# A change to a kernel

A Trainium2 kernel in raw Bass. Each change is traced through the code before it is run; then its result is given, and at the end why.

## The inputs

The reference program's inputs, by name, type and shape:

~~~text
x: float32 [12500, 64]
src: int32 [412500]
dst: int32 [412500]
edge_attr_64: float32 [412500, 64]
L1_gnn_u: float32 [1, 64]
L1_gnn_w1a: float32 [128, 64]
L1_gnn_b1a: float32 [64]
L1_gnn_w1b: float32 [64, 64]
L1_gnn_b1b: float32 [64]
L1_gnn_w2a: float32 [128, 64]
L1_gnn_b2a: float32 [64]
L1_gnn_w2b: float32 [64, 64]
L1_gnn_b2b: float32 [64]
~~~

## The kernel

This version passes the check below. Parts that the changes do not touch are left out, as marked.

~~~python
from contextlib import ExitStack
import concourse.bass as bass
from concourse import mybir
P = 128
TILE = 128
TILES = 8
RING = 4
WINDOW = 64
SPAN = 7
TPS = 18
WIDE = 96
GATHERED = 196
LAG = 3
BY_VECTOR = (3, 8, 13)
CHUNK = 7
# ... lines 16 to 23 left out
AX = mybir.AxisListType
RMAX = bass.bass_isa.ReduceOp.max
def gnn_kernel(nc, x, src, dst, src_c, dst_c, attr, w1a, b1a, w1b, b1b, w2a, b2a, w2b, b2b, out):
    n_nodes, D = out.shape
    NT = x.shape[0] // P
    NCH = NT // CHUNK
    NG = attr.shape[0]
    CW = CHUNK * P
    RW = CHUNK * D
    BANK = 512
    COLS = NT * P + WINDOW
# ... lines 35 to 40 left out
    NS = NC // TPS
    KEYS = SPAN * NT
    HK = KEYS // 2
# ... lines 44 to 48 left out
    with ExitStack() as ctx:
        def sb(name, shape, dt=F32):
            return ctx.enter_context(nc.sbuf_tensor(name, shape, dt))
        def sem(name):
            return ctx.enter_context(nc.semaphore(name))
        tables = [nc.dram_tensor(f"table{k}", [NT * P, D], F32).ap() for k in range(3)]
        psum = ctx.enter_context(nc.psum_tensor("psum", [P, 8 * BANK], F32))
        def bank(b, width=BANK):
            return psum[:, b * BANK:b * BANK + width]
# ... lines 58 to 62 left out
        ring = sb("ring", [P, RING, TILES, D])
# ... lines 64 to 82 left out
        x_rows = sb("x_rows", [P, NT, D])
        rows = sb("rows", [P, NT, D])
        arena = sb("arena", [P, COLS])
# ... lines 86 to 94 stand in the diff
        def in_thirds(n, partitions=P):
            used[0] += n
            assert used[0] <= NT * 3 * D // 2
            return thirds_f[0:partitions, used[0] - n:used[0]]
        src_i = in_thirds(NG * TILES).bitcast(I32)
        dst_t = in_thirds(NC)
# ... lines 101 to 116 stand in the diff
            return arena[:, at_[0] - n:at_[0]]
        dst_i = scratch(NG * TILES).bitcast(I32)
# ... lines 119 to 123 left out
        assert at_[0] <= COLS
        last, minus_first = span_all[:, 0:NG], span_all[:, NG:2 * NG]
# ... lines 126 to 138 stand in the diff
        src_loaded = sem("src_loaded")
        src_narrowed = sem("src_narrowed")
        weights_loaded = sem("weights_loaded")
        pool_consts = sem("pool_consts")
        consts = sem("consts")
# ... lines 144 to 151 stand in the diff
        firsts_spread = sem("firsts_spread")
        limits_reduced = sem("limits_reduced")
        src_c_loaded = sem("src_c_loaded")
        dst_c_loaded = sem("dst_c_loaded")
        x_again = sem("x_again")
        late_consts = sem("late_consts")
        split_step = [sem(f"split_step{k}") for k in range(2)]
        sweep_done = [sem(f"sweep_done{k}") for k in range(3)]
# ... lines 160 to 173 left out
        summed = [sem(f"summed{k}") for k in range(3)]
        attr_loaded = [sem(f"attr_loaded{r}") for r in range(RING)]
# ... lines 176 to 199 stand in the diff
                for r in range(RING):
                    body(n * RING + r, n, r)
            for r in range(NG % RING):
                body(NG // RING * RING + r, NG // RING, r)
        def over_chunks(eng, body):
# ... lines 205 to 210 stand in the diff
            before = eng.value_load(plan[0:1, bass.ds(g, 1), 2:3], min_val=0,
                                    max_val=NG * (n_nodes // WINDOW + 1))
            return first, count, before
        def tile_copied(eng, k, s, t):
            if t < 0:
                s, t = s - 1, t + TPS
            if t in BY_VECTOR:
                eng.wait_ge(copied_v[k], s * len(BY_VECTOR) + BY_VECTOR.index(t) + 2)
            else:
                eng.wait_ge(copied_a[k], s * len(ACT_TILES) + ACT_TILES.index(t) + 2)
        def sums_before(s):
            return s * 3 - 2 if not isinstance(s, int) or s > 1 else s + 1
# ... lines 223 to 245 left out
        def chunk_of(dram, c):
            return dram.rearrange("(c t p) d -> c p t d", p=P, t=CHUNK)[bass.ds(c, 1)]\
                .rearrange("c p t d -> (c p) t d")
        def rows_at(buffer, c):
            return buffer[:, bass.ds(c * CHUNK, CHUNK), :]
        def flat(buffer):
            return buffer[:].rearrange("p t d -> p (t d)")
        block = ctx.enter_context(nc.Block())
        @block.sync
        def _(sp):
            sp.dma_start(dst_i, dst).then_inc(dst_loaded, 16)
            sp.dma_start(x_rows[:], tiled(x)).then_inc(x_loaded, 16)
            sp.dma_start(dst_t.bitcast(I32), dst_c).then_inc(dst_c_loaded, 16)
            sp.dma_start(src_t, src_c).then_inc(src_c_loaded, 16)
            sp.dma_start(src_i, src).then_inc(src_loaded, 16)
# ... lines 261 to 285 stand in the diff
                    .then_inc(attr_loaded[r], 16)
# ... lines 287 to 295 stand in the diff
            if REST:
                sp.dma_start(out[FULL * P:n_nodes, :], rows[0:REST, FULL, :]).then_inc(stored, 16)
            sp.wait_ge(stored, 16 * (whole + (FULL > whole * CHUNK) + (REST > 0)))
        @block.gpsimd
        def _(pool):
            nc.gpsimd.memset(ident[:], 0.0).then_inc(pool_consts, 1)
            nc.gpsimd.memset(flat(src_all)[:, NG * TILES:], 0).then_inc(pool_consts, 1)
# ... lines 303 to 319 left out
            for k in range(3):
                pool.wait_ge(table_stored[k], 16 if k == 0 else 16 * NCH)
                def gather(g, n, r):
                    pool.wait_ge(indices_staged[k], g + 1)
                    pool.nop(nofuse=True)
                    for j in range(TILES):
                        pool.indirect_dma_start(
                            ring[:, r, j, :], None, tables[k],
                            bass.IndirectOffsetOnAxis(ap=staged[:, r, j:j + 1], axis=0),
                        ).then_inc(gathered[k][r], 16)
                def gather_some():
                    with pool.Fori(0, GATHERED // RING) as n:
# ... lines 332 to 334 left out
                    either(pool, gather_some, lambda: over_groups(pool, gather))
                else:
# ... lines 337 to 346 stand in the diff
                nc.scalar.copy(staged[:].rearrange("p r t -> p (r t)"), flat(src_all)[:, 0:RING * TILES])\
                    .then_inc(indices_staged[k], RING)
                def body(g, n, r):
                    act.wait_ge(slot_free[k], g + 3)
                    act.nop(nofuse=True)
                    nc.scalar.copy(staged[:, r, :],
                                   flat(src_all)[:, bass.ds((g + RING) * TILES, TILES)])\
                        .then_inc(indices_staged[k], 1)
                    if k == 2:
                        act.wait_ge(msg_used, g + 1)
                        nc.scalar.activation(
                            msg[:, r % 2, :, 0:D], pre[:, r % 2, :].rearrange("p (t d) -> p t d", d=D),
                            ACT.Relu).then_inc(msg_ready, 1)
# ... lines 360 to 372 left out
                def supertile(s, b, n):
                    stage_keys(s + 1, 1 - b)
                    for t in range(TPS):
                        if t in ACT_TILES:
# ... lines 377 to 379 left out
                            nc.scalar.copy(slot_counts(b, t), tile_counts(t)).then_inc(copied_a[k], 1)
                        if t == 2 and not (isinstance(s, int) and s == 0):
# ... lines 382 to 384 left out
                def narrow():
                    act.wait_ge(split_step[k], 7)
                    act.wait_ge(table_stored[k], 16 if k == 0 else 16 * NCH)
# ... lines 388 to 390 left out
                    over_late_groups(act, lambda g, n, r: stage_indices(g, r))
                if k < 2:
# ... lines 393 to 442 stand in the diff
                first, count, before = group_plan(pe, g)
                with pe.Fori(0, count) as v:
                    pe.wait_ge(hit_built[k], before + v + 1)
                    pe.wait_ge(summed[k], before + v + 1)
                    pe.nop(nofuse=True)
                    for j in range(TILES):
# ... lines 449 to 458 stand in the diff
            pe.wait_ge(plan_c_step, 1)
            for q in range(TPS):
                mm = pe.transpose(psum[0:NS, q * P:(q + 1) * P], dst_t[:, q * NS:(q + 1) * NS], ident[:])
            mm.then_inc(tiles_turned, 1)
            pe.wait_ge(plan_c_step, 4)
            for q in range(0, TPS, 4):
                cols = min(4, TPS - q) * NS
# ... lines 466 to 471 stand in the diff
                    pe.wait_ge(gathered[k][r], GROUP_LANDED * (n + 1))
                    scatter(k, g, ring[:, r], D)
                def place_group(g, n, r, sums_done):
# ... lines 475 to 477 left out
                    pe.nop(nofuse=True)
                    for j in range(TILES):
                        mm = pe.matmul(bank(6, WINDOW)[0:D, :], ring[:, r, j, :], hit[:, j, :],
                                       start=(j == 0), stop=(j == TILES - 1))
                    mm.then_inc(scattered[k], 1)
# ... lines 483 to 488 left out
                def apply(s, b, a, z):
# ... lines 490 to 494 left out
                    for c in range(a, z):
                        mm = pe.matmul(bank(4 + b, 3 * D), weights[:, :, c],
                                       thirds[:, c].rearrange("p a d -> p (a d)"),
                                       start=(c == 0), stop=(c == NT - 1))
                    if z == NT:
                        mm.then_inc(applied[k], 1)
                def supertile(s, b, n):
                    static = isinstance(s, int)
                    for t in range(TPS):
# ... lines 504 to 508 left out
                        for a in range(2):
                            mm = pe.matmul(bank(t % 2 * 2 + a, HK), low_ring[:, slot, :],
                                           key_ring[:, slot, a * HK:(a + 1) * HK], start=True, stop=True)
                        mm.then_inc(counted[k], 1)
# ... lines 513 to 521 left out
                def narrow():
                    pe.wait_ge(split_step[k], 7)
                    over_supertiles(pe, supertile)
                    total = sums_before(NS)
                    apply(NS - 1, 1, 0, NT)
                    place_supertile(NS - 2, total)
# ... lines 528 to 562 stand in the diff
                pe.wait_ge(slot_free[2], g + 1)
                for j in range(TILES // 2):
                    mm = pe.matmul(bank(r % 2)[:, j * P:(j + 1) * P],
                                   attr_ring[:, r, j * TILE:(j + 1) * TILE], w_attr[:], start=True, stop=True)
                mm.then_inc(multiplied, 1)
                pe.wait_ge(msg_ready, g + 3)
# ... lines 569 to 637 stand in the diff
            nc.vector.tensor_reduce(windows, dst_3, AX.X, ALU.min).then_inc(plan_step, 1)
            dve.wait_ge(plan_step, 2)
            nc.vector.tensor_scalar(span[:, NG:2 * NG], windows, -1.0, None, ALU.mult).then_inc(plan_step, 1)
# ... lines 641 to 643 left out
            turned = psum[0:NS, 0:TPS * P].rearrange("p (q e) -> p q e", e=P)
            nc.vector.tensor_reduce(col_min[0:NS, :], turned, AX.X, ALU.min).then_inc(plan_c_step, 1)
            nc.vector.tensor_reduce(col_max[0:NS, :], turned, AX.X, ALU.max).then_inc(plan_c_step, 1)
# ... lines 647 to 654 left out
            nc.vector.tensor_reduce(limits[0:NS, 0, 0:1], col_max[0:NS, :], AX.X, ALU.max).then_inc(plan_c_step, 1)
            dve.wait_ge(pool_consts, 9)
            nc.vector.tensor_tensor(col_b[:, 0:TPS], mask[:], number[:, 0:TPS], ALU.mult).then_inc(plan_c_step, 1)
            dve.wait_ge(plan_c_step, 7)
            nc.vector.tensor_reduce(part_no[:], col_b[:, 0:TPS], AX.X, ALU.add).then_inc(plan_c_step, 1)
            dve.wait_ge(plan_c_step, 8)
            nc.vector.tensor_scalar(part_no[:], part_no[:], -float(SPAN), None, ALU.mult).then_inc(plan_c_step, 1)
            dve.wait_ge(plan_c_step, 9)
            nc.vector.tensor_tensor(part_no[:], part_no[:], tick_i[:], ALU.add).then_inc(plan_c_step, 1)
# ... lines 664 to 671 left out
            nc.vector.tensor_tensor(dst_t, dst_t, first_t, ALU.subtract).then_inc(plan_c_step, 1)
# ... lines 673 to 681 left out
            nc.vector.scalar_tensor_tensor(out=keys_high, in0=dst_t.rearrange("p (s t) -> p s t", t=TPS),
                                           scalar=float(NT), in1=src_t.rearrange("p (s t) -> p s t", t=TPS),
                                           op0=ALU.mult, op1=ALU.add).then_inc(plan_c_step, 1)
# ... lines 685 to 690 left out
            nc.vector.tensor_reduce(slot_node[:], work[:, NC:2 * NC].rearrange("p (s t) -> p s t", t=TPS),
                                    AX.X, ALU.add).then_inc(plan_c_step, 1)
# ... lines 693 to 708 left out
            nc.vector.tensor_tensor(dst_rel[:], dst_3, minus_first.unsqueeze(2).to_broadcast([P, NG, TILES]),
                                    ALU.add).then_inc(plan_step, 1)
            nc.vector.tensor_tensor(windows_i, last, minus_first, ALU.add).then_inc(plan_step, 1)
# ... lines 712 to 737 left out
            def split(k):
                rest = work.rearrange("p (t d) -> p t d", d=D)
                step = split_step[k]
                dve.wait_ge(src_narrowed, 1)
                nc.vector.tensor_copy(thirds[:, :, 0, :], rows[:]).then_inc(step, 1)
                dve.wait_ge(step, 1)
                nc.vector.tensor_tensor(rest, rows[:], thirds[:, :, 0, :], ALU.subtract).then_inc(step, 1)
                dve.wait_ge(step, 2)
                nc.vector.tensor_copy(thirds[:, :, 1, :], rest).then_inc(step, 1)
                dve.wait_ge(step, 3)
                nc.vector.tensor_tensor(rest, rest, thirds[:, :, 1, :], ALU.subtract).then_inc(step, 1)
                dve.wait_ge(step, 4)
                nc.vector.tensor_copy(thirds[:, :, 2, :], rest).then_inc(step, 1)
                dve.wait_ge(step, 5)
                dve.wait_ge(table_stored[k], 16 if k == 0 else 16 * NCH)
                for b in range(2):
                    nc.vector.memset(counts[b][:, TPS * KEYS:P * NT], 0.0).then_inc(step, 1)
            def sweep(k):
# ... lines 756 to 769 left out
                def body(g, n, r):
                    first, count, before = group_plan(dve, g)
                    if k == 2:
                        dve.wait_ge(multiplied, g + 1 + RING)
                        dve.wait_ge(gathered[2][r], GROUP_LANDED * (n + 1))
                        dve.wait_ge(msg_ready, g + 1)
                        nc.vector.tensor_tensor(pre[:, r % 2, :], bank(r % 2),
                                                ring[:, r].rearrange("p t d -> p (t d)"), ALU.add)\
                            .then_inc(slot_free[2], 1)
                    dve.wait_ge(rel_step[k], before + g + 1)
                    dve.nop(nofuse=True)
                    nc.vector.tensor_copy(rel_now[:], dst_rel[:, bass.ds(g, 1), :].rearrange("p g t -> p (g t)"))\
                        .then_inc(rel_step[k], 1)
                    with dve.Fori(0, count) as v:
                        dve.wait_ge(rel_step[k], before + g + v + 2)
                        mark_hits(rel_now[:])
                        dve.wait_ge(hit_built[k], before + v + 1)
                        nc.vector.tensor_scalar(rel_now[:], rel_now[:], -float(WINDOW), None, ALU.add)\
                            .then_inc(rel_step[k], 1)
                        window = window_at(first + v * WINDOW, WINDOW)
                        dve.wait_ge(scattered[k], before + v + 1)
                        dve.wait_ge(summed[k], before + v + 1)
                        dve.nop(nofuse=True)
                        nc.vector.tensor_tensor(window, window, bank(2, WINDOW)[0:width, :], ALU.add)\
                            .then_inc(summed[k], 1)
                    nc.vector.memset(tick[:, 0:1], 0.0).then_inc(slot_free[k] if k < 2 else msg_used, 1)
# ... lines 796 to 805 left out
                def add_parts(s, b):
                    dve.wait_ge(applied[k], s + 1)
                    dve.nop(nofuse=True)
                    nc.vector.tensor_reduce(parts[:], bank(4 + b, 3 * D).rearrange("p (a d) -> p d a", a=3),
                                            AX.X, ALU.add).then_inc(parts_ready[k], 1)
# ... lines 811 to 820 left out
                def supertile(s, b, n):
                    static = isinstance(s, int)
                    dve.wait_ge(keys_staged[k], s + 1)
                    done = sums_before(s)
                    for t in range(TPS):
# ... lines 826 to 840 left out
                        if t == 2 and not (static and s == 0):
                            sum_group(s * 2 - 1, done)
                            done = done + 1
                        if t == 4:
                            mark_group(s * 2)
                        if t == 7 and not (static and s < 2):
                            sum_supertile(s - 2, done)
                            done = done + 1
                        if t == 11:
                            sum_group(s * 2, done)
                            done = done + 1
# ... lines 852 to 856 left out
                def narrow():
                    dve.sem_inc(copied_a[k], 1)
                    dve.sem_inc(copied_v[k], 1)
# ... lines 860 to 867 left out
                if k < 2:
                    either(dve, narrow, lambda: over_groups(dve, body))
# ... lines 870 to 929 stand in the diff
    import concourse.bacc as _bacc
# ... lines 931 to 934 left out
    node_rows = -(-n_nodes // (P * CHUNK)) * P * CHUNK
# ... lines 936 to 963 left out
~~~

## The check

Each version is built for the chip and then run in the instruction-level simulator with its race detector on. The run must end, and the outputs must be finite and agree with the reference within bounds. A version can fail by a data race, a semaphore race, a deadlock, NaN or inf, wrong values, a read of memory that it has not written, or a refusal by the build. The simulator fills memory that was never written with NaN and refuses most reads of bytes that still belong to an earlier tile.

## Change 1, to the kernel above

~~~diff
--- before.py
+++ after.py
@@ -86,9 +86,7 @@
         thirds = sb("thirds", [P, NT, 3, D], BF16)
         col_a = sb("col_a", [P, NT])
         col_b = sb("col_b", [P, NT])
-        stage_t = sb("stage_t", [D, 2, CW])
-        inv_count = stage_t[:, 0, :]
-        mean_t = stage_t[:, 1, :]
+        stage_t = sb("stage_t", [D + 1, 2, CW])
         counts = [flat_[:].rearrange("p t d -> p (t d)").bitcast(BF16) for flat_ in (rows, x_rows)]
         thirds_f = thirds[:].rearrange("p t a d -> p (t a d)").bitcast(F32)
         used = [0]
@@ -101,16 +99,21 @@
         src_t = in_thirds(NC).bitcast(I32)
         first_t = in_thirds(NC)
         used[0] = 0
+        table_rows = in_thirds(NT * D).rearrange("p (t d) -> p t d", d=D)
+        stage_r = in_thirds(2 * RW).rearrange("p (b e) -> p b e", b=2)
+        h_t = in_thirds(CW, D + 1)
+        hid_t = h_t
+        used[0] = 0
         attr_ring = in_thirds(RING * TILES // 2 * TILE).rearrange("p (r e) -> p r e", r=RING)
         pre = in_thirds(2 * TILES * D).rearrange("p (b e) -> p b e", b=2)
         msg = in_thirds(2 * TILES * (D + 1)).rearrange("p (b t d) -> p b t d", b=2, t=TILES)
-        stage_r = in_thirds(2 * RW).rearrange("p (b e) -> p b e", b=2)
-        h_t = in_thirds(CW, D)
-        hid_t = in_thirds(CW, D + 1)
         sums = arena[0:D + 1, :]
         work = arena[:, 0:NT * D]
         LIMITS = 24 + -(-TPS // 4)
-        table_rows = arena[:, NT * D:2 * NT * D]
+        ring_flat = ring[:].rearrange("p r t d -> p (r t d)")
+        centred = [ring_flat[:, b * RW:(b + 1) * RW].rearrange("p (t d) -> p t d", d=D) for b in range(2)]
+        squares = [ring_flat[:, (2 + b) * RW:(3 + b) * RW].rearrange("p (t d) -> p t d", d=D) for b in range(2)]
+        col_n = sb("col_n", [P, 2, 4, CHUNK])
         at_ = [NT * D]
         def scratch(n):
             at_[0] += n
@@ -126,13 +129,11 @@
         ident = sb("ident", [P, P])
         eps = sb("eps", [P, 1])
         w_attr = sb("w_attr", [P, 2 * D])
-        w_node = sb("w_node", [D, D])
-        b1a_all = sb("b1a_all", [P, D])
+        w_node = sb("w_node", [D + 1, 2 * D])
         w1b_b = sb("w1b_b", [D + 1, D])
-        count_all = sb("count_all", [D + 1, D])
-        w2a_h = sb("w2a_h", [D, D])
+        w1b_t = sb("w1b_t", [D, D + 1])
         w2a_m = sb("w2a_m", [D, D])
-        b2a_col = sb("b2a_col", [D, 1])
+        w_sums = sb("w_sums", [D + 1, D + 1])
         w2b_b = sb("w2b_b", [D + 1, D])
         dst_loaded = sem("dst_loaded")
         x_loaded = sem("x_loaded")
@@ -144,8 +145,8 @@
         plan_step = sem("plan_step")
         spans_reduced = sem("spans_reduced")
         plan_ready = sem("plan_ready")
-        norm_step = [sem(f"norm_step{k}") for k in range(2)]
-        std_ready = [sem(f"std_ready{k}") for k in range(2)]
+        norm_step = sem("norm_step")
+        std_ready = sem("std_ready")
         table_stored = [sem(f"table_stored{k}") for k in range(3)]
         plan_c_step = sem("plan_c_step")
         tiles_turned = sem("tiles_turned")
@@ -176,24 +177,31 @@
         multiplied = sem("multiplied")
         msg_ready = sem("msg_ready")
         msg_used = sem("msg_used")
-        sums_staged = [sem(f"sums_staged{k}") for k in range(2)]
-        sums_turned = [sem(f"sums_turned{k}") for k in range(2)]
-        sums_taken = [sem(f"sums_taken{k}") for k in range(2)]
-        h_staged = sem("h_staged")
-        h_turned = sem("h_turned")
-        h_copied = sem("h_copied")
-        projected = sem("projected")
-        biased = sem("biased")
+        sums_staged = sem("sums_staged")
+        sums_turned = sem("sums_turned")
+        sums_taken = sem("sums_taken")
+        m_staged = sem("m_staged")
+        m_turned = sem("m_turned")
+        m_centred = sem("m_centred")
+        m_squared = sem("m_squared")
+        m_summed = sem("m_summed")
+        m_deviation = sem("m_deviation")
+        m_h = sem("m_h")
+        m_h_turned = sem("m_h_turned")
+        m_h_copied = sem("m_h_copied")
+        m_projected = sem("m_projected")
+        m_table = sem("m_table")
+        m_hidden = sem("m_hidden")
         l_staged = sem("l_staged")
-        l_means = sem("l_means")
-        l_count = sem("l_count")
+        l_product = sem("l_product")
         l_mean = sem("l_mean")
+        l_relu = sem("l_relu")
         l_turned = sem("l_turned")
         l_copied = sem("l_copied")
-        l_hidden = sem("l_hidden")
-        l_relu = sem("l_relu")
         l_out = sem("l_out")
         l_rows = sem("l_rows")
+        weights_made = sem("weights_made")
+        weights_step = sem("weights_step")
         stored = sem("stored")
         def over_groups(eng, body):
             with eng.Fori(0, NG // RING) as n:
@@ -205,6 +213,21 @@
             with eng.Fori(0, NCH // 2) as n:
                 for b in range(2):
                     body(n * 2 + b, b)
+        def over_steps(eng, step):
+            for i in range(2):
+                step(i, i)
+            with eng.Fori(1, NCH // 2 - 1) as n:
+                for b in range(2):
+                    step(n * 2 + b, b)
+            for i in range(NCH - 2, NCH + 2):
+                step(i, i % 2)
+        def chunk_in(i, c):
+            return not isinstance(i, int) or 0 <= c < NCH
+        def after(eng, done, count):
+            if not isinstance(count, int) or count > 0:
+                eng.wait_ge(done, count)
+        def projected():
+            return bank(4, CW).rearrange("p (t e) -> p t e", t=CHUNK)
         def group_plan(eng, g):
             first = eng.value_load(plan[0:1, bass.ds(g, 1), 0:1], min_val=0, max_val=n_nodes)
             count = eng.value_load(plan[0:1, bass.ds(g, 1), 1:2], min_val=1, max_val=n_nodes // WINDOW + 1)
@@ -261,25 +284,24 @@
             sp.wait_ge(consts, 1)
             for here, there in (
                 (w_attr[0:D, 0:D], w1a[D:2 * D, :]), (w_attr[D:2 * D, D:2 * D], w1a[D:2 * D, :]),
-                (w_node[:], w1a[0:D, :]), (b1a_all[:], b1a.rearrange("(a d) -> a d", a=1).to_broadcast([P, D])),
+                (w_node[0:D, 0:D], w1a[0:D, :]), (w_node[D:D + 1, 0:D], b1a.rearrange("(a d) -> a d", a=1)),
+                (w_node[0:D, D:2 * D], w2a[0:D, :]), (w_node[D:D + 1, D:2 * D], b2a.rearrange("(a d) -> a d", a=1)),
                 (w1b_b[0:D, :], w1b), (w1b_b[D:D + 1, :], b1b.rearrange("(a d) -> a d", a=1)),
-                (w2a_h[:], w2a[0:D, :]), (w2a_m[:], w2a[D:2 * D, :]),
-                (b2a_col[:], b2a.rearrange("(d a) -> d a", a=1)),
+                (w2a_m[:], w2a[D:2 * D, :]),
                 (w2b_b[0:D, :], w2b), (w2b_b[D:D + 1, :], b2b.rearrange("(a d) -> a d", a=1)),
             ):
                 sp.dma_start(here, there).then_inc(weights_loaded, 16)
-            sp.wait_ge(norm_step[0], 6)
+            sp.wait_ge(norm_step, 6)
             sp.dma_start(tiled(tables[0]), rows[:]).then_inc(table_stored[0], 16)
             with sp.Fori(0, NCH) as c:
-                sp.wait_ge(sums_taken[0], c + 3)
+                sp.wait_ge(sums_taken, c + 3)
                 sp.dma_start(chunk_of(tables[1], c), rows_at(rows, c)).then_inc(table_stored[1], 16)
             sp.wait_ge(sweep_done[1], 1)
             sp.dma_start(x_rows[:], tiled(x)).then_inc(x_again, 16)
             with sp.Fori(0, NCH) as c:
-                sp.wait_ge(biased, c + 3)
-                sp.dma_start(chunk_of(tables[2], c),
-                             rows_at(table_rows.rearrange("p (t d) -> p t d", d=D), c))\
-                    .then_inc(table_stored[2], 16)
+                sp.wait_ge(m_table, c + 1)
+                sp.dma_start(chunk_of(tables[2], c), rows_at(table_rows, c)).then_inc(table_stored[2], 16)
+            sp.wait_ge(table_stored[2], 16 * NCH)
             def load_attr(g, n, r):
                 sp.wait_ge(multiplied, g + 1)
                 sp.dma_start(attr_ring[:, r, :], attr[bass.ds(g, 1)].rearrange("g p e -> (g p) e"))\
@@ -287,9 +309,9 @@
             over_groups(sp, load_attr)
             whole = FULL // CHUNK
             with sp.Fori(0, whole) as c:
-                sp.wait_ge(l_rows, c + 2)
+                sp.wait_ge(l_rows, c + 1)
                 sp.dma_start(chunk_of(out[0:whole * CHUNK * P, :], c), rows_at(rows, c)).then_inc(stored, 16)
-            sp.wait_ge(l_rows, NCH + 1)
+            sp.wait_ge(l_rows, NCH)
             if FULL > whole * CHUNK:
                 sp.dma_start(tiled(out[whole * CHUNK * P:FULL * P, :]), rows[:, whole * CHUNK:FULL, :])\
                     .then_inc(stored, 16)
@@ -337,10 +359,10 @@
                     over_groups(pool, gather)
         @block.scalar
         def _(act):
-            def deviation(k):
-                act.wait_ge(norm_step[k], 5)
+            def deviation():
+                act.wait_ge(norm_step, 5)
                 nc.scalar.activation(col_b[:], col_a[:], ACT.Sqrt, bias=eps[:], scale=1.0 / D)\
-                    .then_inc(std_ready[k], 1)
+                    .then_inc(std_ready, 1)
             def sweep(k):
                 if k:
                     act.wait_ge(sweep_done[k - 1], 1)
@@ -393,50 +415,64 @@
                     either(act, narrow, lambda: over_groups(act, body))
                 else:
                     over_groups(act, body)
-            def stage_sums(k):
-                act.wait_ge(sweep_done[k], 1)
-                def body(c, b):
-                    act.wait_ge(sums_turned[k], c + 1)
+            def stage_sums(c, b):
+                act.wait_ge(sums_turned, c + 1)
+                act.nop(nofuse=True)
+                nc.scalar.activation(stage_t[0:D, b, :], sums[0:D, bass.ds(c * CW, CW)],
+                                     ACT.Relu).then_inc(sums_staged, 1)
+            def norm_and_project(i, b):
+                if chunk_in(i, i - 1):
+                    act.wait_ge(m_centred, i * 4)
+                    nc.scalar.activation(squares[1 - b], centred[1 - b], ACT.Square).then_inc(m_squared, 1)
+                if chunk_in(i, i - 2):
+                    act.wait_ge(m_h_turned, i - 1)
+                    after(act, m_projected, i - 2)
+                    nc.scalar.copy(h_t[0:D, :], bank(2, CW)[0:D, :]).then_inc(m_h_copied, 1)
+                if chunk_in(i, i + 1):
+                    stage_x(i + 1, 1 - b)
+                if chunk_in(i, i - 1):
+                    act.wait_ge(m_summed, i)
+                    nc.scalar.activation(col_n[:, 1 - b, 3, :], col_n[:, 1 - b, 2, :], ACT.Sqrt, bias=eps[:],
+                                         scale=1.0 / D).then_inc(m_deviation, 1)
+                if chunk_in(i, i - 2):
+                    act.wait_ge(m_projected, i - 1)
                     act.nop(nofuse=True)
-                    nc.scalar.activation(stage_t[:, b, :], sums[0:D, bass.ds(c * CW, CW)],
-                                         ACT.Relu if k == 0 else ACT.Copy).then_inc(sums_staged[k], 1)
-                over_chunks(act, body)
+                    nc.scalar.copy(rows_at(table_rows, i - 2), projected()[:, :, 0:D]).then_inc(m_table, 1)
+            def stage_x(c, b):
+                after(act, m_turned, c - 1)
+                act.nop(nofuse=True)
+                nc.scalar.copy(stage_t[0:D, b, :], sums[0:D, bass.ds(c * CW, CW)]).then_inc(m_staged, 1)
             act.wait_ge(consts, 2)
-            deviation(0)
+            deviation()
             act.wait_ge(src_loaded, 16)
             act.wait_ge(pool_consts, 9)
             nc.scalar.copy(flat(src_all)[:, 0:NG * TILES], src_i).then_inc(src_narrowed, 1)
             act.wait_ge(src_narrowed, 1)
             act.wait_ge(plan_ready, 1)
             sweep(0)
-            stage_sums(0)
+            act.wait_ge(sweep_done[0], 1)
+            over_chunks(act, stage_sums)
             sweep(1)
-            stage_sums(1)
-            deviation(1)
-            act.wait_ge(norm_step[1], 6)
-            def stage_h(c, b):
-                act.wait_ge(h_turned, c + 1)
-                act.nop(nofuse=True)
-                nc.scalar.copy(stage_r[:, b, :], flat(rows)[:, bass.ds(c * RW, RW)]).then_inc(h_staged, 1)
-                act.wait_ge(h_turned, c + 3)
-                act.wait_ge(projected, c + 1)
-                nc.scalar.copy(h_t[:], psum[0:D, 0:CW]).then_inc(h_copied, 1)
-            over_chunks(act, stage_h)
+            act.wait_ge(sweep_done[1], 1)
+            stage_x(0, 0)
+            over_steps(act, norm_and_project)
             act.sem_inc(msg_ready, 2)
+            act.wait_ge(late_consts, 2)
             sweep(2)
             act.wait_ge(sweep_done[2], 1)
-            def layer(c, b):
-                act.wait_ge(l_turned, c + 1)
-                act.nop(nofuse=True)
-                nc.scalar.copy(stage_r[:, b, :], flat(rows)[:, bass.ds(c * RW, RW)]).then_inc(l_staged, 1)
-                act.wait_ge(l_turned, c + 3)
-                act.wait_ge(l_hidden, c + 1)
-                nc.scalar.copy(h_t[:], bank(4, CW)[0:D, :]).then_inc(l_copied, 1)
-                act.wait_ge(l_hidden, c + 2)
-                act.wait_ge(l_out, c + 1)
-                nc.scalar.activation(hid_t[0:D, :], bank(6, CW)[0:D, :], ACT.Relu, bias=b2a_col[:])\
-                    .then_inc(l_relu, 1)
-            over_chunks(act, layer)
+            def layer(i, b):
+                if chunk_in(i, i):
+                    after(act, l_product, i - 1)
+                    act.nop(nofuse=True)
+                    nc.scalar.copy(stage_t[:, b, :], sums[:, bass.ds(i * CW, CW)]).then_inc(l_staged, 1)
+                if chunk_in(i, i - 2):
+                    act.wait_ge(l_turned, i - 1)
+                    after(act, l_out, i - 2)
+                    nc.scalar.copy(hid_t[0:D, :], bank(2, CW)[0:D, :]).then_inc(l_copied, 1)
+                if chunk_in(i, i - 1):
+                    act.wait_ge(l_mean, i * 4)
+                    nc.scalar.activation(stage_r[:, 1 - b, :], stage_r[:, 1 - b, :], ACT.Relu).then_inc(l_relu, 1)
+            over_steps(act, layer)
         @block.tensor
         def _(pe):
             def scatter(k, g, values, width):
@@ -449,10 +485,6 @@
                         mm = pe.matmul(bank(2, WINDOW)[0:width, :], values[:, j, 0:width], hit[:, j, :],
                                        start=(j == 0), stop=(j == TILES - 1))
                     mm.then_inc(scattered[k], 1)
-            def by_banks(matmul):
-                for a in range(0, CW, BANK):
-                    mm = matmul(a, min(CW, a + BANK))
-                return mm
             pe.wait_ge(weights_loaded, 16 * 11)
             pe.wait_ge(pool_consts, 9)
             pe.wait_ge(consts, 2)
@@ -466,6 +498,9 @@
                 mm = pe.matmul(bank(q // 4, cols), ones[0:NS, :], first_t[0:NS, q * NS:q * NS + cols],
                                start=True, stop=True)
             mm.then_inc(firsts_spread, 1)
+            pe.transpose(bank(6)[0:D, 0:D + 1], w1b_b[:], ident[0:D + 1, 0:D + 1]).then_inc(weights_made, 1)
+            pe.wait_ge(weights_step, 1)
+            pe.matmul(bank(7)[0:D + 1, 0:D], w1b_t[:], w2a_m[:], start=True, stop=True).then_inc(weights_made, 1)
             pe.wait_ge(plan_ready, 1)
             for k in range(2):
                 def sum_rows(g, n, r):
@@ -528,35 +563,52 @@
                     place_supertile(NS - 1, total + 2)
                     over_late_groups(pe, lambda g, n, r: place_group(g, n, r, g - 2 * NS + total + 3))
                 either(pe, narrow, lambda: over_groups(pe, sum_rows))
-                pe.sem_inc(sums_turned[k], 2)
+                if k == 1:
+                    break
+                pe.sem_inc(sums_turned, 2)
                 def turn(c, b):
-                    pe.wait_ge(sums_staged[k], c + 1)
-                    pe.wait_ge(sums_taken[k], c + 1)
+                    pe.wait_ge(sums_staged, c + 1)
+                    pe.wait_ge(sums_taken, c + 1)
                     pe.nop(nofuse=True)
                     for t in range(CHUNK):
-                        mm = pe.transpose(bank(b)[:, t * D:(t + 1) * D], stage_t[:, b, t * P:(t + 1) * P],
+                        mm = pe.transpose(bank(b)[:, t * D:(t + 1) * D], stage_t[0:D, b, t * P:(t + 1) * P],
                                           ident[0:D, 0:D])
-                    mm.then_inc(sums_turned[k], 1)
+                    mm.then_inc(sums_turned, 1)
                 over_chunks(pe, turn)
-            pe.sem_inc(h_turned, 2)
-            pe.sem_inc(projected, 1)
-            pe.sem_inc(h_copied, 1)
-            def project(c, b):
-                pe.wait_ge(h_staged, c + 1)
-                pe.wait_ge(h_copied, c + 1)
+            def turn_x(c, b):
+                pe.wait_ge(m_staged, c + 1)
+                if not isinstance(c, int) or c >= 2:
+                    pe.wait_ge(m_centred, c * 4 - 7)
                 pe.nop(nofuse=True)
                 for t in range(CHUNK):
-                    mm = pe.transpose(psum[0:D, t * P:(t + 1) * P], stage_r[:, b, t * D:(t + 1) * D], ident[:])
-                mm.then_inc(h_turned, 1)
-                pe.wait_ge(h_copied, c + 2)
-                pe.wait_ge(biased, c + 1)
-                pe.nop(nofuse=True)
-                for t in range(CHUNK):
-                    mm = pe.matmul(bank(2 + b)[:, t * D:(t + 1) * D], h_t[:, t * P:(t + 1) * P], w_node[:],
-                                   start=True, stop=True)
-                mm.then_inc(projected, 1)
-            over_chunks(pe, project)
+                    mm = pe.transpose(bank(b)[:, t * D:(t + 1) * D], stage_t[0:D, b, t * P:(t + 1) * P],
+                                      ident[0:D, 0:D])
+                mm.then_inc(m_turned, 1)
+            def norm_and_project(i, b):
+                if chunk_in(i, i - 2):
+                    pe.wait_ge(m_h_copied, i - 1)
+                    after(pe, m_table, i - 2)
+                    after(pe, m_hidden, i - 2)
+                    pe.nop(nofuse=True)
+                    for t in range(CHUNK):
+                        mm = pe.matmul(projected()[:, t, :], h_t[:, t * P:(t + 1) * P], w_node[:],
+                                       start=True, stop=True)
+                    mm.then_inc(m_projected, 1)
+                if chunk_in(i, i + 1):
+                    turn_x(i + 1, 1 - b)
+                if chunk_in(i, i - 1):
+                    pe.wait_ge(m_h, i * 2)
+                    after(pe, m_h_copied, i - 1)
+                    pe.nop(nofuse=True)
+                    for t in range(CHUNK):
+                        mm = pe.transpose(bank(2, CW)[0:D, t * P:(t + 1) * P],
+                                          stage_r[:, 1 - b, t * D:(t + 1) * D], ident[:])
+                    mm.then_inc(m_h_turned, 1)
+            pe.wait_ge(sweep_done[1], 1)
             pe.wait_ge(late_consts, 1)
+            turn_x(0, 0)
+            over_steps(pe, norm_and_project)
+            pe.wait_ge(late_consts, 2)
             pe.sem_inc(multiplied, RING)
             def messages(g, n, r):
                 pe.wait_ge(attr_loaded[r], 16 * (n + 1))
@@ -569,69 +621,65 @@
                 scatter(2, g, msg[:, r % 2], D + 1)
             over_groups(pe, messages)
             pe.wait_ge(sweep_done[2], 1)
-            pe.sem_inc(l_turned, 2)
-            pe.sem_inc(l_hidden, 1)
-            pe.sem_inc(l_out, 1)
-            def layer(c, b):
-                pe.wait_ge(l_rows, c + 1)
-                pe.nop(nofuse=True)
-                by_banks(lambda a, z: pe.matmul(psum[0:D, a:z], w1b_b[:], sums[:, bass.ds(c * CW + a, z - a)],
-                                                start=True, stop=True))
-                by_banks(lambda a, z: pe.matmul(psum[0:D, 2 * BANK + a:2 * BANK + z], count_all[:],
-                                                sums[:, bass.ds(c * CW + a, z - a)],
-                                                start=True, stop=True)).then_inc(l_means, 1)
-                pe.wait_ge(l_staged, c + 1)
-                pe.wait_ge(l_copied, c + 1)
-                pe.nop(nofuse=True)
-                for t in range(CHUNK):
-                    mm = pe.transpose(bank(4, CW)[0:D, t * P:(t + 1) * P], stage_r[:, b, t * D:(t + 1) * D],
-                                      ident[:])
-                mm.then_inc(l_turned, 1)
-                pe.wait_ge(l_copied, c + 2)
-                pe.wait_ge(l_relu, c + 1)
-                pe.nop(nofuse=True)
-                by_banks(lambda a, z: pe.matmul(psum[0:D, 6 * BANK + a:6 * BANK + z], w2a_h[:], h_t[:, a:z],
-                                                start=True, stop=False))
-                pe.wait_ge(l_mean, c + 2)
-                pe.nop(nofuse=True)
-                by_banks(lambda a, z: pe.matmul(psum[0:D, 6 * BANK + a:6 * BANK + z], w2a_m[:], mean_t[:, a:z],
-                                                start=False, stop=True)).then_inc(l_hidden, 1)
-                pe.wait_ge(l_relu, c + 2)
-                pe.nop(nofuse=True)
-                for t in range(CHUNK):
-                    mm = pe.matmul(bank(0)[:, t * D:(t + 1) * D], hid_t[:, t * P:(t + 1) * P], w2b_b[:],
-                                   start=True, stop=True)
-                mm.then_inc(l_out, 1)
-            over_chunks(pe, layer)
+            def layer(i, b):
+                if chunk_in(i, i):
+                    pe.wait_ge(l_staged, i + 1)
+                    if not isinstance(i, int) or i >= 2:
+                        pe.wait_ge(l_mean, i * 4 - 5)
+                    pe.nop(nofuse=True)
+                    for t in range(CHUNK):
+                        mm = pe.matmul(bank(b)[:, t * (D + 1):(t + 1) * (D + 1)],
+                                       stage_t[:, b, t * P:(t + 1) * P], w_sums[:], start=True, stop=True)
+                    mm.then_inc(l_product, 1)
+                if chunk_in(i, i - 2):
+                    pe.wait_ge(l_copied, i - 1)
+                    if isinstance(i, int):
+                        after(pe, l_rows, i - 3)
+                    else:
+                        pe.wait_ge(l_mean, i * 4 - 4)
+                    pe.nop(nofuse=True)
+                    for t in range(CHUNK):
+                        mm = pe.matmul(bank(4 + b)[:, t * D:(t + 1) * D], hid_t[:, t * P:(t + 1) * P], w2b_b[:],
+                                       start=True, stop=True)
+                    mm.then_inc(l_out, 1)
+                if chunk_in(i, i - 1):
+                    pe.wait_ge(l_relu, i)
+                    after(pe, l_copied, i - 1)
+                    pe.nop(nofuse=True)
+                    for t in range(CHUNK):
+                        mm = pe.transpose(bank(2, CW)[0:D, t * P:(t + 1) * P],
+                                          stage_r[:, 1 - b, t * D:(t + 1) * D], ident[:])
+                    mm.then_inc(l_turned, 1)
+            over_steps(pe, layer)
         @block.vector
         def _(dve):
-            def norm(k):
+            def norm():
                 rows3 = work.rearrange("p (t d) -> p t d", d=D)
                 def spread(col):
                     return col[:].unsqueeze(2).to_broadcast([P, NT, D])
-                nc.vector.tensor_reduce(col_a[:], x_rows[:], AX.X, ALU.add).then_inc(norm_step[k], 1)
-                dve.wait_ge(norm_step[k], 1)
-                nc.vector.tensor_scalar(col_b[:], col_a[:], 1.0 / D, None, ALU.mult).then_inc(norm_step[k], 1)
-                dve.wait_ge(norm_step[k], 2)
+                nc.vector.tensor_reduce(col_a[:], x_rows[:], AX.X, ALU.add).then_inc(norm_step, 1)
+                dve.wait_ge(norm_step, 1)
+                nc.vector.tensor_scalar(col_b[:], col_a[:], 1.0 / D, None, ALU.mult).then_inc(norm_step, 1)
+                dve.wait_ge(norm_step, 2)
                 nc.vector.tensor_tensor(rows3, x_rows[:], spread(col_b), ALU.subtract)\
-                    .then_inc(norm_step[k], 1)
-                dve.wait_ge(norm_step[k], 3)
-                nc.vector.tensor_tensor(flat(rows), work, work, ALU.mult).then_inc(norm_step[k], 1)
-                dve.wait_ge(norm_step[k], 4)
-                nc.vector.tensor_reduce(col_a[:], rows[:], AX.X, ALU.add).then_inc(norm_step[k], 1)
-                dve.wait_ge(std_ready[k], 1)
-                nc.vector.reciprocal(col_a[:], col_b[:]).then_inc(std_ready[k], 1)
-                dve.wait_ge(std_ready[k], 2)
+                    .then_inc(norm_step, 1)
+                dve.wait_ge(norm_step, 3)
+                nc.vector.tensor_tensor(flat(rows), work, work, ALU.mult).then_inc(norm_step, 1)
+                dve.wait_ge(norm_step, 4)
+                nc.vector.tensor_reduce(col_a[:], rows[:], AX.X, ALU.add).then_inc(norm_step, 1)
+                dve.wait_ge(std_ready, 1)
+                nc.vector.reciprocal(col_a[:], col_b[:]).then_inc(std_ready, 1)
+                dve.wait_ge(std_ready, 2)
                 nc.vector.scalar_tensor_tensor(out=rows[:], in0=rows3, scalar=0.0, in1=spread(col_a),
-                                               op0=ALU.max, op1=ALU.mult).then_inc(norm_step[k], 1)
+                                               op0=ALU.max, op1=ALU.mult).then_inc(norm_step, 1)
             nc.vector.memset(w_attr[:], 0.0).then_inc(consts, 1)
             nc.vector.memset(eps[:], EPS)
-            nc.vector.memset(count_all[0:D, :], 0.0)
-            nc.vector.memset(count_all[D:D + 1, :], 1.0)
+            nc.vector.memset(w_sums[0:D, D:D + 1], 0.0)
+            nc.vector.memset(w_sums[D:D + 1, D:D + 1], 1.0)
             nc.vector.memset(limits[:, 0], 0.0)
             nc.vector.memset(ones[:], 1.0).then_inc(consts, 1)
             dve.wait_ge(x_loaded, 16)
-            norm(0)
+            norm()
             dst_3 = dst_i.rearrange("p (g t) -> p g t", t=TILES)
             dve.wait_ge(dst_loaded, 16)
             nc.vector.tensor_reduce(span[:, 0:NG], dst_3, AX.X, ALU.max).then_inc(plan_step, 1)
@@ -870,60 +918,92 @@
                 else:
                     over_groups(dve, body)
                 nc.vector.memset(tick[:, 1 + k:2 + k], 0.0).then_inc(sweep_done[k], 1)
-            for k in range(2):
-                if k:
-                    dve.wait_ge(sums_staged[0], NCH)
-                    dve.wait_ge(sums_taken[0], NCH + 2)
-                split(k)
-                dve.wait_ge(split_step[k], 7)
-                sweep(k)
-                if k:
-                    dve.wait_ge(x_again, 16)
-                dve.sem_inc(sums_taken[k], 2)
-                def take(c, b):
-                    dve.wait_ge(sums_turned[k], c + 3)
+            dve.wait_ge(weights_made, 1)
+            nc.vector.tensor_copy(w1b_t[:], bank(6)[0:D, 0:D + 1]).then_inc(weights_step, 1)
+            dve.wait_ge(weights_made, 2)
+            nc.vector.tensor_copy(w_sums[:, 0:D], bank(7)[0:D + 1, 0:D]).then_inc(weights_step, 1)
+            split(0)
+            dve.wait_ge(split_step[0], 7)
+            sweep(0)
+            dve.sem_inc(sums_taken, 2)
+            def take(c, b):
+                dve.wait_ge(sums_turned, c + 3)
+                dve.nop(nofuse=True)
+                nc.vector.tensor_copy(rows_at(rows, c), bank(b, RW).rearrange("p (t d) -> p t d", d=D))\
+                    .then_inc(sums_taken, 1)
+            over_chunks(dve, take)
+            dve.wait_ge(sums_staged, NCH)
+            dve.wait_ge(sums_taken, NCH + 2)
+            split(1)
+            dve.wait_ge(split_step[1], 7)
+            sweep(1)
+            nc.vector.memset(h_t[D:D + 1, :], 1.0).then_inc(late_consts, 1)
+            dve.wait_ge(x_again, 16)
+            def norm_and_project(i, b):
+                def spread(col):
+                    return col.unsqueeze(2).to_broadcast([P, CHUNK, D])
+                if chunk_in(i, i - 1):
+                    dve.wait_ge(m_squared, i)
+                    nc.vector.tensor_reduce(col_n[:, 1 - b, 2, :], squares[1 - b], AX.X, ALU.add)\
+                        .then_inc(m_summed, 1)
+                if chunk_in(i, i):
+                    x_now = rows_at(x_rows, i)
+                    dve.wait_ge(m_turned, i + 1)
                     dve.nop(nofuse=True)
-                    turned = bank(b, RW).rearrange("p (t d) -> p t d", d=D)
-                    if k == 0:
-                        nc.vector.tensor_copy(rows_at(rows, c), turned).then_inc(sums_taken[0], 1)
-                    else:
-                        nc.vector.tensor_tensor(rows_at(x_rows, c), rows_at(x_rows, c), turned, ALU.add)\
-                            .then_inc(sums_taken[1], 1)
-                over_chunks(dve, take)
-            dve.wait_ge(sums_taken[1], NCH + 2)
-            dve.wait_ge(table_stored[1], 16 * NCH)
-            norm(1)
-            dve.sem_inc(biased, 2)
-            nc.vector.memset(hid_t[D:D + 1, :], 1.0)
+                    nc.vector.tensor_tensor(x_now, x_now, bank(b, RW).rearrange("p (t d) -> p t d", d=D),
+                                            ALU.add).then_inc(m_centred, 1)
+                    dve.wait_ge(m_centred, i * 4 + 1)
+                    dve.nop(nofuse=True)
+                    nc.vector.tensor_reduce(col_n[:, b, 0, :], x_now, AX.X, ALU.add).then_inc(m_centred, 1)
+                    dve.wait_ge(m_centred, i * 4 + 2)
+                    nc.vector.tensor_scalar(col_n[:, b, 1, :], col_n[:, b, 0, :], 1.0 / D, None, ALU.mult)\
+                        .then_inc(m_centred, 1)
+                    dve.wait_ge(m_centred, i * 4 + 3)
+                    dve.nop(nofuse=True)
+                    nc.vector.tensor_tensor(centred[b], x_now, spread(col_n[:, b, 1, :]), ALU.subtract)\
+                        .then_inc(m_centred, 1)
+                if chunk_in(i, i - 1):
+                    dve.wait_ge(m_deviation, i)
+                    nc.vector.reciprocal(col_n[:, 1 - b, 3, :], col_n[:, 1 - b, 3, :]).then_inc(m_h, 1)
+                    dve.wait_ge(m_h, i * 2 - 1)
+                    nc.vector.scalar_tensor_tensor(
+                        out=stage_r[:, 1 - b, :].rearrange("p (t d) -> p t d", d=D), in0=centred[1 - b],
+                        scalar=0.0, in1=spread(col_n[:, 1 - b, 3, :]), op0=ALU.max, op1=ALU.mult)\
+                        .then_inc(m_h, 1)
+                if chunk_in(i, i - 2):
+                    dve.wait_ge(m_projected, i - 1)
+                    dve.wait_ge(m_table, i - 1)
+                    dve.nop(nofuse=True)
+                    nc.vector.tensor_copy(rows_at(rows, i - 2), projected()[:, :, D:2 * D]).then_inc(m_hidden, 1)
+            over_steps(dve, norm_and_project)
+            dve.wait_ge(table_stored[2], 16 * NCH)
             nc.vector.memset(msg[:, :, :, D:D + 1], 1.0).then_inc(late_consts, 1)
-            def bias(c, b):
-                dve.wait_ge(projected, c + 2)
-                dve.nop(nofuse=True)
-                nc.vector.tensor_tensor(rows_at(table_rows.rearrange("p (t d) -> p t d", d=D), c),
-                                        bank(2 + b, RW).rearrange("p (t d) -> p t d", d=D),
-                                        b1a_all[:].unsqueeze(1).to_broadcast([P, CHUNK, D]), ALU.add)\
-                    .then_inc(biased, 1)
-            over_chunks(dve, bias)
-            dve.wait_ge(table_stored[2], 16 * NCH)
             sweep(2)
-            dve.sem_inc(l_mean, 1)
-            dve.sem_inc(l_rows, 1)
-            dve.sem_inc(l_relu, 1)
-            dve.sem_inc(l_copied, 1)
-            def layer(c, b):
-                dve.wait_ge(l_means, c + 1)
-                dve.wait_ge(l_hidden, c + 1)
-                nc.vector.tensor_scalar(inv_count, psum[0:D, 2 * BANK:2 * BANK + CW], 1.0, None, ALU.max)\
-                    .then_inc(l_count, 1)
-                dve.wait_ge(l_count, c * 2 + 1)
-                nc.vector.reciprocal(inv_count, inv_count).then_inc(l_count, 1)
-                dve.wait_ge(l_count, c * 2 + 2)
-                nc.vector.tensor_tensor(mean_t, psum[0:D, 0:CW], inv_count, ALU.mult).then_inc(l_mean, 1)
-                dve.wait_ge(l_out, c + 2)
-                dve.nop(nofuse=True)
-                nc.vector.tensor_tensor(rows_at(rows, c), bank(0, RW).rearrange("p (t d) -> p t d", d=D),
-                                        rows_at(x_rows, c), ALU.add).then_inc(l_rows, 1)
-            over_chunks(dve, layer)
+            def layer(i, b):
+                if chunk_in(i, i):
+                    product = bank(b, CHUNK * (D + 1)).rearrange("p (t d) -> p t d", d=D + 1)
+                    here = stage_r[:, b, :].rearrange("p (t d) -> p t d", d=D)
+                    dve.wait_ge(l_product, i + 1)
+                    if not isinstance(i, int) or i >= 2:
+                        dve.wait_ge(l_turned, i - 1)
+                    dve.nop(nofuse=True)
+                    nc.vector.tensor_scalar(col_n[:, b, 0, :], product[:, :, D], 1.0, None, ALU.max)\
+                        .then_inc(l_mean, 1)
+                    dve.wait_ge(l_mean, i * 4 + 1)
+                    nc.vector.reciprocal(col_n[:, b, 1, :], col_n[:, b, 0, :]).then_inc(l_mean, 1)
+                    dve.wait_ge(l_mean, i * 4 + 2)
+                    nc.vector.tensor_tensor(here, product[:, :, 0:D],
+                                            col_n[:, b, 1, :].unsqueeze(2).to_broadcast([P, CHUNK, D]),
+                                            ALU.mult).then_inc(l_mean, 1)
+                    dve.wait_ge(l_mean, i * 4 + 3)
+                    dve.nop(nofuse=True)
+                    nc.vector.tensor_tensor(here, here, rows_at(rows, i), ALU.add).then_inc(l_mean, 1)
+                if chunk_in(i, i - 2):
+                    dve.wait_ge(l_out, i - 1)
+                    dve.nop(nofuse=True)
+                    nc.vector.tensor_tensor(rows_at(rows, i - 2), bank(4 + b, RW).rearrange("p (t d) -> p t d", d=D),
+                                            rows_at(x_rows, i - 2), ALU.add).then_inc(l_rows, 1)
+            over_steps(dve, layer)
 def kernel(x, src, dst, edge_attr_64, L1_gnn_u, L1_gnn_w1a, L1_gnn_b1a, L1_gnn_w1b, L1_gnn_b1b,
            L1_gnn_w2a, L1_gnn_b2a, L1_gnn_w2b, L1_gnn_b2b):
     import numpy as _np
~~~

### Trace

1. Hunks in order.
- `stage_t` grows to D+1 partitions, and `inv_count`/`mean_t` go.
- `thirds` is re-carved: `table_rows`, `stage_r` and `h_t` (= `hid_t`) form one layout; `attr_ring`, `pre` and `msg` form another from offset 0. `centred`/`squares` alias `ring`, and `col_n` is new.
- Weights: `w_node` becomes [D+1, 2D]; `w1b_t` and `w_sums` are new; `b1a_all`, `count_all`, `w2a_h` and `b2a_col` go.
- Semaphores: `m_*`, a new `l_*` set, `weights_made`, `weights_step`. Helpers: `over_steps`, `chunk_in`, `after`, `projected`.
- SP: weight loads, table 2 stores, a `table_stored[2]` wait, `l_rows` counts.
- ACT, PE and DVE: the norm/project phase and the final layer become pipelines skewed over i.

2. Weight loads: w_attr 2, w_node 4, w1b_b 2, w2a_m 1, w2b_b 2, which is 11. PE's `wait_ge(weights_loaded, 16 * 11)` matches.

3. Space in `thirds_f`, with D = 64 (w_attr has 2D columns filled from two D halves for 128-row tiles). The layout needs NT*64 + 2*448 + 896 and may use NT*96, so NT >= 56. With CHUNK = 7 and pairs of chunks, that means NCH >= 8. The second layout is 2048 + 1024 + 1040 = 4112 floats. `ring` has 4*8*64 = 2048 floats and `centred` plus `squares` take 4*448 = 1792. Does the second layout hit `h_t`'s row of ones? `h_t` starts at NT*64 + 896, at least 4480, past 4112. It survives sweep 2.

4. `attr_ring`, `pre` and `msg` overlap `table_rows`. SP has `sp.wait_ge(table_stored[2], 16 * NCH)` before `load_attr`. DVE has the same wait before it writes `msg`'s column and `pre`. ACT waits `late_consts` 2, incremented after that wait. All three are closed.

5. New weights. The transpose of `w1b_b` [65,64] goes to bank 6 as [64,65], DVE copies it to `w1b_t`, and PE multiplies into bank 7 as [65,64]. The earlier transposes reach psum column 2304, in bank 4, so banks 6 and 7 are free. PE waits `weights_step` 1, which DVE gives after its planning; the PE results that printed planning needs (`tiles_turned`, `firsts_spread`) are already issued. DVE fills `w_sums` column D with zeros and a one, before `consts` 2. Algebra: sums·(w1b_b·w2a_m), divided by the count, plus h·w2a_h + b2a, then Relu. It agrees with the old formula.

6. `over_steps`: i = 0, 1 static, then n from 1 to NCH/2 - 2 gives i = 2..NCH-3, then NCH-2..NCH+1. Every chunk passes each stage once.

7. Norm phase, i = 0..2. ACT stages 0 and 1; PE turns 0 into bank 0 and 1 into bank 1; DVE centres 0 (`m_centred` 4). At i = 1 ACT squares 0, DVE reduces (`m_summed` 1), centres 1, ACT takes the root, DVE makes h(0) (`m_h` 2), and PE turns it. At i = 2 ACT copies h(0), PE projects it, ACT writes the table and DVE, after `m_table` 1, takes the hidden half. No wait points backwards.

8. Its reuse. `turn_x(c)` needs the add of c-2: 4(c-2)+1 = 4c-7, as written. Banks 2-3 are guarded by `m_h_copied` i-1, banks 4-5 by `m_table` and `m_hidden` i-2. `stage_r` for chunk i-1 was last read by the turn of i-3. In steady state `m_turned` i+1 comes from a later PE instruction. At i = NCH that wait is absent, but DVE at i = NCH-1 waited for `m_projected` NCH-2, also a later PE instruction. Closed.

9. Old contents of `rows`: `split(1)` waits `table_stored[1]` at 16*NCH before its memsets, so the hidden values land after those stores. `x_rows` is reloaded under `x_again`.

10. Layer, front half. Product width is 7*65 = 455, inside one bank. Product(i) overwrites bank b, last read by the third operation of chunk i-2: 4(i-2)+3 = 4i-5, as waited. `stage_t` is guarded by `l_product` i-1, and `stage_r` by `l_turned` i-1. `hid_t` is guarded by `l_out` i-2, and banks 2-3 by `l_copied` i-1.

11. Layer, output banks. PE writes `bank(4 + b)` for chunk i-2. The preceding user of that bank is chunk i-4, read by DVE in its iteration i-2 by `tensor_tensor(rows_at(rows, i - 2), bank(4 + b, RW)...).then_inc(l_rows, 1)`. Is that read finished? For static i the wait is `l_rows` i-3, exactly rows(i-4). For loop i it is `pe.wait_ge(l_mean, i * 4 - 4)`.

12. Each chunk adds four to `l_mean`, so 4i-4 is reached by the last add of chunk i-2. In DVE's iteration i-2, `if chunk_in(i, i)` stands first and the rows block second. The read of chunk i-4 is therefore issued after the increment that PE waits for. Numbers: i = 4, b = 0. PE waits `l_mean` 12, given by the last add of chunk 2 in DVE iteration 2. DVE then issues the read of bank 4 for chunk 0. PE may write chunk 2's output to bank 4. With NCH >= 8 the loop includes i = 4 and 5.

13. Does another path order them? Out(2) also follows `l_copied` 3. ACT's copy(2) follows `l_turned` 3, which follows `l_relu` 3, which needs `l_mean` 12: the same value. `l_staged` 5 rests on `l_product` and ACT order. Product(4) needs `l_mean` 11. `l_rows` is waited for only by static steps. Nothing PE sees postdates DVE's rows(0). By time, the chain relu, turn, copy, out is long while DVE needs only `l_out` 1, so values would probably be right. The order is nevertheless absent. The Trainium skill's PSUM page makes a TensorE write and a VectorE read of one bank and quadrant at once a collision, so a semaphore must separate them.

14. Remaining: SP's `l_rows` c+1 and NCH fit an uninitialised-at-zero count. The tail steps NCH-2 to NCH+1 use the exact `l_rows` wait, and the in-place Relu waits for 4i.

15. Forecast: the build and values look sound, and no deadlock appears. The `l_mean` 4i-4 wait leaves PE's write of banks 4/5 unordered with DVE's read of chunk i-4. A race detector working by order should report this data race first; only one tied to actual timing would let it through.

Verdict before the run: it fails with a data race (chance of passing: 13 in 100).

### Result

The version failed with a data race.

~~~text
PsumBankConflict: PSUM bank conflict (core 0): PE WRITE(psum) and the earlier DVE READ(psum) both use PSUM bank 4, partitions 0-31, and nothing orders them: the earlier instruction is DVE instruction #11153 and engine PE is only synchronized with DVE instructions through #11152.
Prior Instruction I-10307 : DVE TensorTensor out=[dt.float32@rows_set:R[DVE_tmp_10318][[6272, 128], [1, 448]]] in=[dt.float32@psum_set+2048:[[4096, 128], [1, 448]], dt.float32@x_rows_set:R[DVE_tmp_10316][[6272, 128], [1, 448]]] op=AluOpType.add  update:S[l_rows]++1
Current Instruction I-6344 :  PE Matmult out=[dt.float32@psum_set+2048:[[4096, 128], [1, 64]]] in=[dt.float32@w2b_b_set:[[64, 65], [1, 64]], dt.float32@thirds_set+7168:[[9408, 65], [1, 128]]] start_tensor_calc=True stop_tensor_calc=True tile_size=(128, 128) tile_position=(0, 0) 
~~~

## Trying a fix

Steps 11 to 13 found this: the I-10307 read of bank 4 (#11153) lies beyond PE's known #11152 when I-6344 writes. The loop needs a count from `l_rows`; `i - 3` would be -1 at i = 2, so `i - 2` serves. No other printed bank wait shows the slip.

~~~diff
--- before.py
+++ after.py
@@ -637,5 +637,5 @@
                         after(pe, l_rows, i - 3)
                     else:
-                        pe.wait_ge(l_mean, i * 4 - 4)
+                        pe.wait_ge(l_rows, i - 2)
                     pe.nop(nofuse=True)
                     for t in range(CHUNK):
~~~

A count of i-2 covers the read of chunk i-3, hence that of chunk i-4 in the same bank. At i = 2 it is zero. No cycle arises: DVE's read of chunk i-3 needs `l_out` i-2, which PE gave one step earlier, and that DVE step's `l_product` i is also older. The static tail keeps its exact count. The remaining risk is a fault in the later layer steps that the first stop hid. Chance of passing: 88 in 100.

The patched version passed the check.

The pass confirms the cause in the simulator; the version was not run on a chip. The patch cures the race but adds order: PE also waits for the read of chunk i-3, in the other output bank, giving up that overlap. A starting `sem_inc` on `l_rows`, with every `l_rows` wait raised, would allow the exact count. "The loop needs a count from `l_rows`" is false: an increment from another counter serves too if it is ordered after the read and does not itself depend on the PE write that waits for it.

## Why change 1 failed

The deciding rule is in the message and in the Trainium skill's PSUM page: a TensorE write and a VectorE access of one bank and quadrant must be ordered. Before the change, `pe.wait_ge(l_rows, c + 1)` held PE on the reader's own counter. If the two accesses overlapped on a chip, the page gives `PSUM_COLLISION` and wrong read data. Whether timing makes them overlap is not run.

The trace in hindsight. Steps 11 to 13 decided it, and the result bears them out: no other path orders PE behind the read. Step 13 has one false clause: "`l_rows` is waited for only by static steps". SP also waits for it, with `sp.wait_ge(l_rows, c + 1)` inside a Fori; among PE's waits the clause holds, so the finding stands. Step 13's "values would probably be right" remains unsettled. Step 5 leans on DVE planning lines partly left out, but the patched version's pass shows no fault there in the simulator.

To carry over. When a skewed pipeline guards a PSUM bank with another stage's counter instead of the reader's own, list that engine's instructions in order and check that the awaited increment belongs to the read itself or to an instruction ordered after it, on loop trips as well as static ones.
